# A change to a kernel

A Trainium2 kernel in Tile. Each change is traced through the code before it is run; then its result is given, and at the end why.

## The inputs

From the reference program:

~~~python
kernel_name = 'mk_gps_d1_gnn_r16_cd2c35'
~~~

The reference program's inputs, by name, type and shape:

~~~text
x: float32 [625, 1024]
src: int32 [20000]
dst: int32 [20000]
L0_gnn_W_self0: float32 [1024, 1024]
L0_gnn_W_neigh0: float32 [1024, 1024]
L0_gnn_b0: float32 [1024]
L0_gnn_W_self1: float32 [1024, 1024]
L0_gnn_W_neigh1: float32 [1024, 1024]
L0_gnn_b1: float32 [1024]
L0_mix_Wq: float32 [1024, 1024]
L0_mix_Wk: float32 [1024, 1024]
L0_mix_Wv: float32 [1024, 1024]
L0_mix_Wo: float32 [1024, 1024]
L0_mix_bo: float32 [1024]
L0_ffn_router_w: float32 [1024, 8]
L0_ffn_w1: float32 [8, 1024, 1024]
L0_ffn_w2: float32 [8, 1024, 1024]
L0_ffn_shared_gate_up: float32 [1024, 2048]
L0_ffn_shared_down: float32 [1024, 1024]
L0_ffn_shared_gate_w: float32 [1024, 1]
~~~

## The kernel

This version passes the check below. Parts that the changes do not touch are left out, as marked.

~~~python
from contextlib import ExitStack
import concourse.bass as bass
import concourse.tile as tile
from concourse import mybir
from concourse.bass import ds
from concourse._compat import with_exitstack
from concourse.masks import make_identity
F32 = mybir.dt.float32
F32R = mybir.dt.float32r
F16 = mybir.dt.float16
BF16 = mybir.dt.bfloat16
I32 = mybir.dt.int32
U32 = mybir.dt.uint32
AF = mybir.ActivationFunctionType
ALU = mybir.AluOpType
AX = mybir.AxisListType
N = 625
T = 125
NT = N // T
NP = N + 1
# ... lines 21 to 31 stand in the diff
OVB = 6
ROWS = REG + OVB * 128
# ... lines 34 to 40 stand in the diff
MAGIC = 1.5 * 2.0 ** 23
@with_exitstack
def gps_layer(ctx: ExitStack, tc: tile.TileContext, x, src, dst,
              ws0, wn0, b0, ws1, wn1, b1, wq, wk, wv, wo, bo,
              router_w, w1, w2, sgu, sdown, sgw, out):
    nc = tc.nc
    const = ctx.enter_context(tc.tile_pool(name="const", bufs=1))
    big = ctx.enter_context(tc.tile_pool(name="big", bufs=6))
    wts = ctx.enter_context(tc.tile_pool(name="wts", bufs=3))
    tmp = ctx.enter_context(tc.tile_pool(name="tmp", bufs=5))
    small = ctx.enter_context(tc.tile_pool(name="small", bufs=4))
    psum = ctx.enter_context(tc.tile_pool(name="psum", bufs=8, space=bass.MemoryType.PSUM))
    dram = ctx.enter_context(tc.tile_pool(name="dram", bufs=1, space=bass.MemoryType.DRAM))
    def slot_t(name, dt=F32R):
        t = big.tile([128, KT, NP], dt, name=name, tag="big")
        return t
    def slot_n(name, dt=F32):
        t = big.tile([128, NT, D], dt, name=name, tag="big")
        return t
    def bank(name="ps"):
        return psum.tile([128, 512], F32, name=name, tag="ps")
    def split(srcap, hi, lo, eng=None):
        return (nc.scalar.copy(hi, srcap), (eng or nc.vector).tensor_sub(lo, srcap, hi.bitcast(F32)))
    class Stream:
        def __init__(self, ahead, pair=None):
            self.pair, self.one, self.ready = pair, None, []
# ... lines 67 to 69 left out
        def add(self, ap):
            self.todo.append(ap)
        def load(self, upto):
            while self.loaded < min(upto, len(self.todo), self.stop or upto):
# ... lines 74 to 76 left out
                if self.one is not None:
                    r = self.one
                elif self.more is not None and self.loaded % 2:
                    r = self.more.tile([128, D], F32, name="wmore", tag="wmore", bufs=MORE)
                else:
                    r = wts.tile([128, D], F32, name="wraw", tag="wraw")
# ... lines 83 to 88 left out
        def next(self, eng=None):
            if self.ready:
                return self.ready.pop(0)
            i = self.used
            self.used += 1
            self.load(max(i + self.ahead, i + 1))
            ap = self.todo[i]
            r = self.raw.pop(i)
            if self.pair is not None:
                hi, lo = self.pair[:, i % 2, 0, :], self.pair[:, i % 2, 1, :]
            else:
                hi = wts.tile([128, D], F32R, name="whi", tag="whi")
                lo = wts.tile([128, D], F32R, name="wlo", tag="wlo")
            split(r, hi, lo, eng)
            b = ap.shape[2]
            return (hi.rearrange("p (a b) -> p a b", b=b), lo.rearrange("p (a b) -> p a b", b=b))
# ... lines 105 to 107 left out
    def rows_ap(w, half, u):
        return w.rearrange("(k p) n -> p k n", p=128)[:, 2 * u:2 * u + 2, half * 512:(half + 1) * 512]
    def row_aps(w):
        return [rows_ap(w, half, u) for half in range(2) for u in range(4)]
# ... lines 112 to 114 left out
    def add_ws(w, base=0):
        for o in range(KT):
            st.add(cols_ap(w, base + o))
    def add_ts(w):
        for ap in row_aps(w):
            st.add(ap)
# ... lines 121 to 128 left out
    for o in range(KT):
        st.add(cols_ap(sgu, o))
        st.add(cols_ap(sgu, KT + o))
    def turned_aps(w):
        return [rows_ap(w, half, u) for half, u in TURNED]
    turns, turn_v = None, {}
    def ranked(w, aps, r, i):
        if r not in turn_v:
            turn_v[r] = nc.sync.value_load(turns[0:1, r:r + 1], min_val=0, max_val=NE - 1)
        return aps(w[ds(turn_v[r], 1)].rearrange("e k n -> (e k) n"))[i]
    for r in RANKS:
        for w, aps in ((w1, pair_aps), (w2, row_aps)) if r < WIDE else ((w1, row_aps), (w2, turned_aps)):
            for i in range(8):
                st.add(lambda w=w, aps=aps, r=r, i=i: ranked(w, aps, r, i))
    st.stop = len(st.todo)
    add_ts(sdown)
    def ts_half(xh, xl, accs, first=True, last=True, step=None):
        for u in range(4):
            wh, wl = st.next()
            for t in range(NT):
                c = slice(t * T, (t + 1) * T)
                for k in range(2):
                    kt = 2 * u + k
                    f = first and kt == 0
                    s = last and kt == KT - 1
                    nc.tensor.matmul(accs[t][:T, :], xh[:, kt, c], wh[:, k, :], start=f, stop=False)
                    nc.tensor.matmul(accs[t][:T, :], xh[:, kt, c], wl[:, k, :], start=False, stop=False)
                    nc.tensor.matmul(accs[t][:T, :], xl[:, kt, c], wh[:, k, :], start=False, stop=s)
            if step:
                step(u)
    def ws_tile(xh, xl, accs, parts, last=True, w=None, step=None):
        wh, wl = w or st.next()
        for kt in range(KT):
            for (c0, n), ps in zip(parts, accs):
                c = slice(c0, c0 + n)
                s = last and kt == KT - 1
                nc.tensor.matmul(ps[:, :n], wh[:, kt, :], xh[:, kt, c], start=kt == 0, stop=False)
                nc.tensor.matmul(ps[:, :n], wh[:, kt, :], xl[:, kt, c], start=False, stop=False)
# ... lines 167 to 172 stand in the diff
    nc.vector.memset(warm, 1.0)
# ... lines 174 to 181 stand in the diff
    psw = bank("pswarm")
    for i in range(WARM):
        nc.tensor.matmul(psw, cold[:, :128], cold, start=i == 0, stop=i == WARM - 1)
    mid = edgep.tile([128, 1], F32, name="mid")
    nc.gpsimd.memset(mid, MAGIC)
    def stats(xt, mv, half=None, order=None):
        st6 = half if half is not None else small.tile([128, 2, 6], F32, name="bnst")
        for h in range(2):
            if half is None:
                order(nc.vector.bn_stats(st6[:T, h, :], xt[:, h * 512:(h + 1) * 512]))
        nc.vector.bn_aggr(mv, st6[:T])
    def inv_std(var, y, z, a):
        nc.vector.tensor_scalar(a, var, EPS, None, op0=ALU.add)
# ... lines 195 to 198 left out
        nc.vector.tensor_scalar(z, z, -0.5, 1.5, op0=ALU.mult, op1=ALU.add)
        nc.vector.tensor_mul(y, y, z)
    def normalise(eng, yt, xt, mean, y, z):
        if eng is nc.vector:
            nc.vector.tensor_scalar(yt, xt, mean, y, op0=ALU.subtract, op1=ALU.mult)
        else:
            nc.vector.scalar_tensor_tensor(z, mean, -1.0, y, op0=ALU.mult, op1=ALU.mult)
            nc.scalar.activation(yt, xt, AF.Identity, bias=z, scale=y)
    def by_k(nat):
        return nat.rearrange("p (c k) -> p k c", k=KT)
    def to_t(nat, t, hi, lo, order=None):
        for g in range(2):
            ps = bank("pst").rearrange("p (a b) -> p a b", b=128)
            for k in range(4):
                kt = 4 * g + k
                tr = nc.tensor.transpose(ps[:, k, :T], nat[:, kt], ident[:T, :T])
                if order:
                    order(tr)
            done = split(ps[:, :, :T], hi[:, 4 * g:4 * g + 4, t * T:(t + 1) * T],
                         lo[:, 4 * g:4 * g + 4, t * T:(t + 1) * T])
        return done
    def pad(*tiles):
        for t in tiles:
            nc.vector.memset(t[:, :, N:NP].bitcast(F32), 0.0)
    def recip(dsttile, a, scratch):
        nc.vector.reciprocal(dsttile, a)
        nc.vector.scalar_tensor_tensor(scratch, dsttile, -1.0, a, op0=ALU.mult, op1=ALU.mult)
        nc.vector.tensor_scalar(scratch, scratch, 2.0, None, op0=ALU.add)
# ... lines 227 to 233 stand in the diff
        keep(nc.sync.dma_start(xts[:T, t, :], x[t * T:(t + 1) * T, :]))
# ... lines 235 to 241 stand in the diff
    lnv = const.tile([128, NT, 2], F32, name="lnv")
    lnt = const.tile([128, 3, NT], F32, name="lnt")
    def first_stats(t):
        stats(xts[:T, t, :], lnv[:T, t, :], order=keep)
    def first_norm(a, b):
        inv_std(lnv[:T, a:b, 1], lnt[:T, 0, a:b], lnt[:T, 1, a:b], lnt[:T, 2, a:b])
        y, z = lnt[:T, 0, :], lnt[:T, 1, :]
        nc.vector.scalar_tensor_tensor(z[:, a:b], lnv[:T, a:b, 0], -1.0, y[:, a:b], op0=ALU.mult, op1=ALU.mult)
        for t in range(a, b):
            xt = xts[:T, t, :]
            if t % 2:
                nc.scalar.activation(xt, xt, AF.Identity, bias=z[:, t:t + 1], scale=y[:, t:t + 1])
            else:
# ... lines 255 to 271 stand in the diff
        first_norm(0, 2)
        first_stats(2)
# ... lines 274 to 281 stand in the diff
    def keys_back(o):
        ke = kbuf[:, o % 3, :N]
        for t0, n in ((0, 3), (3, 2)):
            ps = bank("pskt").rearrange("p (a b) -> p a b", b=128)
            for t in range(n):
                nc.tensor.transpose(ps[:T, t, :], ke[:, (t0 + t) * T:(t0 + t + 1) * T], ident)
            nc.scalar.copy(knat[:T, t0:t0 + n, o * 128:(o + 1) * 128], ps[:T, :n, :])
    def keys_exp(o):
        ke = kbuf[:, o % 3, :N]
        mx = small.tile([128, 2], F32, name="mx")
        nc.vector.reduce_max(mx[:, 0:1], ke, axis=AX.X)
        nc.vector.tensor_scalar(mx[:, 1:2], mx[:, 0:1], -1.0, None, op0=ALU.mult)
        nc.scalar.activation(ke, ke, AF.Exp, bias=mx[:, 1:2], accum_out=ksum[:, o:o + 1])
    wks, kps = {}, [None]
    def keys_step(s):
# ... lines 297 to 299 left out
        if s in (0, 2, 4):
            wks[o] = st.next(nc.gpsimd)
        if (o, i, h) == (1, 1, 0):
            wks[3] = st.next(nc.gpsimd)
        if i == 0 and h == 0 and 2 < o < 2 * KT - 1:
            wks[o + 1] = st.next(nc.gpsimd if o < KT else None)
        if h == 0:
            kps[0] = bank("psk")
        wh, wl = wks[o]
        c0, n = ((0, 2 * T), (2 * T, NP - 2 * T))[i] if o < 3 else PARTS[i]
        c, ps = slice(c0, c0 + n), kps[0]
        for kt in range(4 * h, 4 * h + 4):
            nc.tensor.matmul(ps[:, :n], wh[:, kt, :], xnh[:, kt, c], start=kt == 0, stop=False)
            nc.tensor.matmul(ps[:, :n], wh[:, kt, :], xnl[:, kt, c], start=False, stop=False)
            nc.tensor.matmul(ps[:, :n], wl[:, kt, :], xnh[:, kt, c], start=False, stop=kt == KT - 1)
        if h == 1:
            n = min(n, N - c0)
            if o < KT:
                nc.scalar.copy(kbuf[:, o % 3, c0:c0 + n], ps[:, :n])
            else:
                nc.scalar.activation(hself[:, o - KT, c0:c0 + n], ps[:, :n], AF.Identity,
                                     bias=b0t[:, o - KT:o - KT + 1])
    ks = [0]
    def keys_steps(n):
        for _ in range(n):
            k = ks[0]
            ks[0] += 1
            if 8 <= k < 4 * KT + 8 and k % 4 == 0:
                keys_exp((k - 8) // 4)
            if 12 <= k < 4 * KT + 12 and k % 4 == 0:
                keys_back((k - 12) // 4)
            if k < 8 * KT:
                keys_step(k)
    with tc.high_priority():
        keys_steps(4)
        first_stats(3)
        first_stats(4)
        first_norm(2, NT)
        first_turn(2, keep)
# ... lines 339 to 423 stand in the diff
    psb = bank("psb")
# ... lines 425 to 466 stand in the diff
            nc.tensor.transpose(ps[:, t, :T], degs[:T, 2, t0 + t:t0 + t + 1].to_broadcast([T, 128]), ident[:T, :T])
        nc.scalar.copy(dinv[:, t0 * T:(t0 + n) * T].rearrange("p (a b) -> p a b", b=T), ps[:, :n, :T])
    xsd = dram.tile([ROWS, D], F32, name="xsd")
    ysd = dram.tile([ROWS, D], F32, name="ysd")
    zt = const.tile([128, 256], F32, name="zt")
    zrows = [(xsd, r) for r in range(0, ROWS, 256)] + [(ysd, r) for r in range(REG, ROWS, 256)]
    def fill():
        for i, (buf, r) in enumerate(zrows):
            if i:
                nc.gpsimd.memset(zt, 0.0)
            else:
                nc.gpsimd.tensor_scalar(zt, hself[:, 7, :256], 0.0, 0.0, op0=ALU.max, op1=ALU.min)
            nc.gpsimd.dma_start(buf[r:r + 256, :].rearrange("(p a) (c d) -> p (a c) d", p=128, d=256),
                                zt[:, None, :].to_broadcast([128, 8, 256]))
    fill()
    qt = slot_t("qt", F32)
    def queries_back(half, t, q):
        qf = q.rearrange("p h d -> p (h d)")
        pt = bank("psqt").rearrange("p (a b) -> p a b", b=128)
        for k in range(4):
            nc.tensor.transpose(pt[:, k, :T], qf[:T, k * 128:(k + 1) * 128], ident[:T, :T])
        nc.scalar.copy(qt[:, 4 * half:4 * half + 4, t * T:(t + 1) * T], pt[:, :, :T])
    def queries(half, accs):
        for t in range(NT):
            ps = accs[t][:T, :].rearrange("p (h d) -> p h d", d=64)
            q = tmp.tile([128, 8, 64], F32, name="q", tag="tmp")
            qm = small.tile([128, 3, 8], F32, name="qm")
            nc.vector.reduce_max(qm[:T, 0, :], ps, axis=AX.X)
            nc.vector.tensor_tensor(q[:T], ps, qm[:T, 0, :, None].to_broadcast([T, 8, 64]), op=ALU.subtract)
            nc.scalar.activation(q[:T], q[:T], AF.Exp)
            nc.vector.reduce_sum(qm[:T, 0, :], q[:T], axis=AX.X)
            recip(qm[:T, 1, :], qm[:T, 0, :], qm[:T, 2, :])
# ... lines 499 to 522 stand in the diff
    for half in range(2):
        accs = [bank("psv") for _ in range(NT)]
        ts_half(xnh, xnl, accs, step=lambda u: values_step(half, u))
        vnat = vnat or slot_n("vnat")
        for t in range(NT):
            (nc.scalar.copy if t % 2 else nc.vector.tensor_copy)(
# ... lines 529 to 535 stand in the diff
        for t in range(NT):
            c = slice(o * 128, (o + 1) * 128)
            nc.tensor.matmul(ps[:, :128], knat[:T, t, c], vnat[:T, t, c], start=t == 0, stop=t == NT - 1)
        for h in range(2):
            r = slice(h * 64, (h + 1) * 64)
            nc.vector.tensor_scalar(cbd[r, o, r], ps[r, r], krs[r, o:o + 1], None, op0=ALU.mult)
    aoh, aol = slot_t("aoh"), slot_t("aol")
    for o in range(KT):
        for c0, n in PARTS:
            n = min(n, N - c0)
            ps = bank("psa")
            nc.tensor.matmul(ps[:, :n], cbd[:, o, :], qt[:, o, c0:c0 + n], start=True, stop=True)
            split(ps[:, :n], aoh[:, o, c0:c0 + n], aol[:, o, c0:c0 + n])
    bsums = big.tile([128, 2, D], F32, name="bsums", tag="big")
    bsum = bsums[:, 0, :]
    nc.gpsimd.dma_start(bsum[:T], b1[None, :].to_broadcast([T, D]))
    nc.gpsimd.dma_start(bsums[:T, 1, :], bo[None, :].to_broadcast([T, D]))
    nc.gpsimd.tensor_add(bsum[:T], bsum[:T], bsums[:T, 1, :])
    accd = dram.tile([N, D], F32, name="accd")
    for half in range(2):
        hs = slice(half * 512, (half + 1) * 512)
        accs = [bank("pso") for _ in range(NT)]
        ts_half(aoh, aol, accs)
        for t in range(NT):
            xr = tmp.tile([128, 512], F32, name="xr", tag="tmp")
            nc.gpsimd.dma_start(xr[:T], x[t * T:(t + 1) * T, hs])
            nc.gpsimd.tensor_add(xr[:T], xr[:T], bsum[:T, hs])
            nc.vector.tensor_add(xr[:T], accs[t][:T, :], xr[:T])
            nc.gpsimd.dma_start(accd[t * T:(t + 1) * T, hs], xr[:T])
    def neighbours(xh, xl, gh, gl):
        for half in range(2):
            hs = slice(half * 512, (half + 1) * 512)
            accs = [bank("psg") for _ in range(NT)]
            ts_half(xh, xl, accs)
            for t in range(NT):
# ... lines 571 to 582 stand in the diff
        nc.vector.scalar_tensor_tensor(htl[:, o, :N], hr[:, :N], 0.0, hth[:, o, :N].bitcast(F32),
                                       op0=ALU.max, op1=ALU.subtract)
    hrs = None
    for group in ((0, 1, 2), (3, 4, 5), (6, 7)):
        accs = {o: [bank("psag") for _ in PARTS] for o in group}
        def part(o, s, g, a, start=False, stop=False):
            for (c0, n), ps in zip(PARTS, accs[o]):
                nc.tensor.matmul(ps[:, :n], g[:T, s, o * 128:(o + 1) * 128], a[:T, s, c0:c0 + n],
                                 start=start, stop=stop)
        for o in group:
            part(o, 0, g0h, ath, start=True)
# ... lines 594 to 604 stand in the diff
            for (c0, n), ps in zip(PARTS, accs[o]):
                c = slice(c0, min(c0 + n, N))
                nc.vector.tensor_mul(hr[:, c], ps[:, :min(n, N - c0)], dinv[:, c])
            nc.vector.tensor_add(hr[:, :N], hr[:, :N], hself[:, o, :N])
            nc.scalar.activation(hth[:, o, :N], hr[:, :N], AF.Relu)
# ... lines 610 to 613 left out
    g1h, g1l = slot_n("g1h", F32R), slot_n("g1l", F32R)
    neighbours(hth, htl, g1h, g1l)
    x2 = slot_n("x2")
    for half in range(2):
        hs = slice(half * 512, (half + 1) * 512)
        accs = [bank("psx") for _ in range(NT)]
        ts_half(hth, htl, accs)
# ... lines 621 to 626 stand in the diff
            to_t(by_k(xfn[:T, t, :]), t, xfh, xfl, tc.keep_in_program_order)
    def last_mean(group, before=(), after={}):
        accs = {t: [bank("psm") for _ in range(2)] for t in group}
        def mean(t, s, a, g, start=False, stop=False):
            for h in range(2):
                nc.tensor.matmul(accs[t][h][:T, :], a[:T, s, t * T:(t + 1) * T], g[:T, s, h * 512:(h + 1) * 512],
                                 start=start, stop=stop)
        for t in group:
            mean(t, 0, ath, g1h, start=True)
# ... lines 636 to 647 stand in the diff
                xh = x2[:T, t, h * 512:(h + 1) * 512]
                nc.vector.scalar_tensor_tensor(xh, accs[t][h][:T, :], degs[:T, 2, t:t + 1], xh,
                                               op0=ALU.mult, op1=ALU.add)
                nc.vector.bn_stats(xst[:T, t, h, :], xh)
            last_norm(t)
            turn(after.get(t, ()))
    xfh, xfl, xfn = slot_t("xfh"), slot_t("xfl"), slot_n("xfn")
    pad(xfh, xfl)
    def last_norm(t):
        stats(None, lnv[:T, t, :], xst[:, t])
        y, z, a = (lnt[:T, i, t:t + 1] for i in range(3))
        inv_std(lnv[:T, t, 1:2], y, z, a)
        normalise(nc.scalar if t < NT - 1 else nc.vector, by_k(xfn[:T, t, :]),
# ... lines 661 to 666 stand in the diff
    nc.gpsimd.memset(rwf, 0.0)
    nc.gpsimd.dma_start(rwf[:, :, 0:NE], router_w.rearrange("(k p) e -> p k e", p=128))
    nc.gpsimd.dma_start(rwf[:, :, NE:NE + 1], sgw.rearrange("(k p) e -> p k e", p=128))
    rwp = late.tile([128, KT, 2, 10], F32R, name="rwp")
    rwz = late.tile([128, KT, 2, 10], F32R, name="rwz")
    split(rwf, rwp[:, :, 0, :], rwp[:, :, 1, :])
    nc.gpsimd.memset(rwz.bitcast(F32), 0.0)
    nc.gpsimd.tensor_copy(rwz[:, :, 0, :], rwp[:, :, 0, :].bitcast(F32))
    lgt = late.tile([20, NP], F32, name="lgt")
    def logits():
        for c0, n in PARTS:
            ps = bank("psr")
            c = slice(c0, c0 + n)
# ... lines 680 to 683 left out
    SPARTS = ((0, 3 * T - 1), (3 * T - 1, NP - 3 * T + 1))
    def shared_mul(o, g, u):
        for i, (c0, n) in enumerate(SPARTS):
            n = min(n, N - c0)
            sx = tmp.tile([128, 3 * T], F32, name="sgt", tag="tmp")
            nc.scalar.activation(sx[:, :n], g[i][:, :n], AF.Silu)
            nc.vector.tensor_mul(sx[:, :n], sx[:, :n], u[i][:, :n])
            split(sx[:, :n], sth[:, o, c0:c0 + n], stl[:, o, c0:c0 + n])
    wg, wu = st.next(), st.next()
    ga, up = [bank("psga")], [bank("psup")]
    ws_tile(xfh, xfl, ga, SPARTS[:1], w=wg)
    turn((3,))
    ws_tile(xfh, xfl, up, SPARTS[:1], w=wu)
    to_t(by_k(xfn[:T, 4, :]), 4, xfh, xfl)
    ga.append(bank("psga"))
    up.append(bank("psup"))
# ... lines 700 to 705 left out
    nc.gpsimd.iota(it8, pattern=[[1, NE]], base=0, channel_multiplier=0,
                   allow_small_or_imprecise_dtypes=True)
    onesb = late.tile([128, 128], BF16, name="onesb")
    nc.vector.memset(onesb, 1.0)
    before = late.tile([128, 128], BF16, name="before")
    jp = late.tile([128, 128], F32, name="jp")
    nc.gpsimd.iota(jp, pattern=[[1, 128]], base=0, channel_multiplier=-1,
                   allow_small_or_imprecise_dtypes=True)
    nc.vector.tensor_scalar(before, jp, 0.0, None, op0=ALU.is_gt)
    def rt(name, *shape, dt=F32):
        return late.tile([128, *shape], dt, name=name)
    bc = lambda ap, n: ap[:, :, None].to_broadcast([T, NT, n])
    b8 = lambda ap: ap[:, None, :].to_broadcast([T, NT, NE])
# ... lines 719 to 723 left out
    def expert_load(row, blocks):
        xb = late.tile([128, 2, D], F32, name="xb")
        if blocks == 1:
            after_scatters(nc.gpsimd.dma_start(xb[:, 0, :], xsd[ds(row, 128), :]))
        else:
            for q in range(4):
                after_scatters(nc.gpsimd.dma_start(
                    xb[q * 32:(q + 1) * 32].rearrange("r b f -> r (b f)").rearrange("r (t f) -> r t f", f=256),
                    xsd[ds(row, 256), q * 256:(q + 1) * 256].rearrange("(t r) f -> r t f", r=32)))
        return xb
    def expert_in(xb, blocks):
        xs = big.tile([128, 2, KT, 128 * blocks], F32R, name="xs", tag="big")
        if blocks == 1:
            for g in range(2):
                ps = bank("psxt").rearrange("p (a b) -> p a b", b=128)
                for k in range(4):
                    nc.tensor.transpose(ps[:, k, :], by_k(xb[:, 0, :])[:, 4 * g + k], ident)
                split(ps, xs[:, 0, 4 * g:4 * g + 4, :], xs[:, 1, 4 * g:4 * g + 4, :])
        else:
            for b in range(2):
                rows = xb[:, b, :].rearrange("p (t c k) -> p t k c", k=KT, c=32)
                for g in range(2):
                    k = slice(4 * g, 4 * g + 4)
                    raw = tmp.tile([128, 4, 128], F32, name="raw", tag="tmp")
                    tc.keep_in_program_order(nc.vector.transpose(
                        raw.rearrange("p k (t r) -> p t k r", r=32), rows[:, :, k]))
                    split(raw, xs[:, 0, k, b * 128:(b + 1) * 128], xs[:, 1, k, b * 128:(b + 1) * 128], nc.gpsimd)
# ... lines 751 to 755 left out
    r8 = lambda ap, n=T: ap[:, None, :].to_broadcast([n, NE, NE])
    c8 = lambda ap, n=T: ap[:, :, None].to_broadcast([n, NE, NE])
    turns = rt("turns", NE, dt=I32)
    for o in range(1, KT):
        if o == 2:
            lg, lgl = rt("lg", NT, 10), rt("lgl", NT, 10)
            pst = bank("pslt").rearrange("p (t e) -> p t e", e=32)
            for t in range(NT):
                nc.tensor.transpose(pst[:T, t, :20], lgt[:20, t * T:(t + 1) * T], ident[:20, :20])
            nc.scalar.copy(lgl[:T], pst[:T, :NT, 10:20])
# ... lines 766 to 768 left out
            nc.vector.reduce_max(pm[:T], lg[:T, :, :NE], axis=AX.X)
            nc.vector.tensor_tensor(prob[:T], lg[:T, :, :NE], bc(pm[:T], NE), op=ALU.subtract)
            nc.scalar.activation(prob[:T], prob[:T], AF.Exp)
            nc.vector.reduce_sum(pm[:T], prob[:T], axis=AX.X)
            recip(pq[:T], pm[:T], pscr[:T])
            nc.vector.tensor_tensor(prob[:T], prob[:T], bc(pq[:T], NE), op=ALU.mult)
# ... lines 775 to 786 left out
            hot = rt("hot", NT, NE, dt=BF16)
            nc.vector.tensor_add(hot[:T], oh[0][:T], oh[1][:T])
        if o == 3:
# ... lines 790 to 805 left out
            base, cap = rt("base", NE), rt("cap", NE)
# ... lines 807 to 878 left out
        for half in range(2):
# ... lines 880 to 887 left out
        for b, acc in enumerate(accs):
# ... lines 889 to 897 left out
    def expert_narrow(row, xs, nxt, between=None):
        he = big.tile([128, 2, KT, 128], F32R, name="he", tag="big")
        s = [None, None]
        def turn(g):
# ... lines 902 to 905 left out
        for half in range(2):
            acc = bank("pse")
# ... lines 908 to 912 left out
            s[half] = tmp.tile([128, 512], F32, name="set", tag="tmp")
            nc.scalar.activation(s[half], acc, AF.Silu)
        r = between() if between else None
        accs = [bank("psy") for _ in range(2)]
        for i, (half, u) in enumerate(TURNED):
# ... lines 918 to 921 left out
        for half in range(2):
# ... lines 923 to 938 left out
    with tc.If(n_over > 0):
        with tc.For_i(0, n_over, 1) as j:
            ej = nc.values_load(oi[0:1, ds(j, 1)], min_val=0, max_val=NE - 1)
            row = REG + j * 128
# ... lines 943 to 956 left out
    for half in range(2):
        hs = slice(half * 512, (half + 1) * 512)
        accs = [bank("psz") for _ in range(NT)]
# ... lines 960 to 991 left out
~~~

## The check

Each version is built for the chip and then run in the instruction-level simulator with its race detector on. The run must end, and the outputs must be finite and agree with the reference within bounds. A version can fail by a data race, a semaphore race, a deadlock, NaN or inf, wrong values, a read of memory that it has not written, or a refusal by the build. The simulator fills memory that was never written with NaN and refuses most reads of bytes that still belong to an earlier tile. Tile gives a tile its slot at its first write; tiles of one tag take their slots in the order in which the code first writes them, while other ready work may be reordered; a deadlock over slots is found when the kernel is built.

## Change 1, to the kernel above

~~~diff
--- before.py
+++ after.py
@@ -21,11 +21,11 @@
 D = 1024
 KT = D // 128
 E = 20000
-SUB = 5
-NSUB = E // (T * SUB)
-GS = 6
-NG = -(-NSUB // GS)
+NG = 10
+CH = E // (T * NG)
+WIN = 128
 HW = 313
+RING = 22
 NE = 8
 WIDE = 6
 REG = 128 * (NE + WIDE)
@@ -34,7 +34,6 @@
 TURNED = [(half, 2 * g + u) for g in range(2) for half in range(2) for u in range(2)]
 RANKS = (0, 1, 2, 6, 3, 4, 5, 7)
 WARM = 20
-SW = 2
 MORE = 3
 PARTS = ((0, 314), (314, 312))
 EPS = 1e-5
@@ -167,6 +166,8 @@
                 nc.tensor.matmul(ps[:, :n], wl[:, kt, :], xh[:, kt, c], start=False, stop=s)
             if step:
                 step()
+    at_ctx = ExitStack()
+    atp = at_ctx.enter_context(tc.tile_pool(name="atp", bufs=1))
     edge_ctx = ExitStack()
     edgep = edge_ctx.enter_context(tc.tile_pool(name="edgep", bufs=1))
     warm = const.tile([1, 1], F32, name="warm")
@@ -174,8 +175,8 @@
     nc.scalar.activation(warm, warm, AF.Sqrt)
     ident = const.tile([128, 128], F32, name="ident")
     make_identity(nc, ident)
-    iota = edgep.tile([128, N], F16, name="iota")
-    nc.gpsimd.iota(iota, pattern=[[1, N]], base=0, channel_multiplier=0,
+    iota = edgep.tile([128, NP], F16, name="iota")
+    nc.gpsimd.iota(iota, pattern=[[1, NP]], base=0, channel_multiplier=0,
                    allow_small_or_imprecise_dtypes=True)
     cold = edgep.tile([128, 512], BF16, name="cold")
     nc.vector.memset(cold, 0.0)
@@ -227,7 +228,7 @@
         nc.vector.tensor_mul(dsttile, dsttile, scratch)
     xnh, xnl = slot_t("xnh"), slot_t("xnl")
     pad(xnh, xnl)
-    ei = big.tile([128, 2, SUB * T], I32, name="ei", tag="big")
+    ei = big.tile([128, 2, CH * T], I32, name="ei", tag="big")
     xts = big.tile([128, NT, D], F32, name="xts", tag="big")
     keep = tc.keep_in_program_order
     def load_x(t):
@@ -235,7 +236,7 @@
     for t in range(2):
         load_x(t)
     for i, e in enumerate((src, dst)):
-        keep(nc.sync.dma_start(ei[:NSUB, i, :], e.rearrange("(p c) -> p c", p=NSUB)))
+        keep(nc.sync.dma_start(ei[:NG, i, :], e.rearrange("(p c) -> p c", p=NG)))
     st.load(1)
     for t in range(2, NT):
         load_x(t)
@@ -255,17 +256,18 @@
                 nc.vector.tensor_scalar(xt, xt, lnv[:T, t, 0:1], y[:, t:t + 1], op0=ALU.subtract, op1=ALU.mult)
     def first_turn(t, order=None):
         return to_t(xts[:T, t, :].rearrange("p (k c) -> p k c", c=128), t, xnh, xnl, order)
-    edges = big.tile([128, 4, SUB * T], F32, name="edges", tag="big")
-    nc.scalar.copy(edges[:NSUB, 0:2, :], ei[:NSUB])
-    edt = edgep.tile([128, 2 * SUB, NSUB], F32, name="edt")
-    sval = edgep.tile([128, SUB, NSUB], F32, name="sval")
-    nval = edgep.tile([128, SUB, NSUB], F32, name="nval")
-    pse = bank("psed").rearrange("p (a b) -> p a b", b=NSUB)
-    for i in range(2 * SUB):
-        nc.tensor.transpose(pse[:T, i, :], edges[:NSUB, i // SUB, (i % SUB) * T:(i % SUB + 1) * T],
-                            ident[:NSUB, :NSUB])
-    nc.scalar.copy(edt[:T], pse[:T, :2 * SUB, :])
-    esrc, edst = edt[:T, :SUB, :], edt[:T, SUB:, :]
+    edges = big.tile([128, 2, CH * T], F32, name="edges", tag="big")
+    nc.scalar.copy(edges[:NG], ei[:NG])
+    edt = edgep.tile([128, 2 * CH, NG], F32, name="edt")
+    pse = bank("psed")[:, :2 * CH * NG].rearrange("p (a b) -> p a b", b=NG)
+    for i in range(2 * CH):
+        nc.tensor.transpose(pse[:T, i, :], edges[:NG, i // CH, (i % CH) * T:(i % CH + 1) * T], ident[:NG, :NG])
+    nc.scalar.copy(edt[:T], pse[:T])
+    esrc, edst = edt[:T, :CH, :], edt[:T, CH:, :]
+    psf = bank("psf")
+    nc.tensor.transpose(psf[:, :NG], edges[:NG, 1, 0:1].to_broadcast([NG, 128]), ident[:NG, :NG])
+    first_dst = edgep.tile([128, NG], F32, name="first_dst")
+    nc.scalar.copy(first_dst, psf[:, :NG])
     with tc.high_priority():
         for t in range(2):
             first_stats(t)
@@ -274,8 +276,8 @@
         for t in range(2):
             first_turn(t)
     shared = big.tile([128, 8 * NP], F32, name="shared", tag="big")
-    araw = shared[:, :NT * NP].rearrange("p (j s) -> p j s", s=NP)
-    kbuf = shared[:, NT * NP:].rearrange("p (i s) -> p i s", s=NP)
+    cnts = shared[:, :NG * NP // 2].bitcast(F16).rearrange("p (g s) -> p g s", s=NP)
+    kbuf = shared[:, 5 * NP:].rearrange("p (i s) -> p i s", s=NP)
     ksum = const.tile([128, KT], F32, name="ksum")
     krs = const.tile([128, KT], F32, name="krs")
     kscr = const.tile([128, KT], F32, name="kscr")
@@ -339,85 +341,54 @@
         keys_steps(2)
         first_turn(3, keep)
         last = first_turn(4, keep)
-    ext = const.tile([32, 8], F32, name="ext")
-    keep(nc.vector.reduce_max(ext[:NSUB, 0:1], edges[:NSUB, 1, :], axis=AX.X))
-    keep(nc.vector.tensor_reduce(ext[:NSUB, 1:2], edges[:NSUB, 1, :], axis=AX.X, op=ALU.min))
-    nc.vector.tensor_scalar(ext[:NSUB, 2:4], ext[:NSUB, 0:2], float(T), None, op0=ALU.is_ge)
-    for j in range(2, NT):
-        nc.vector.scalar_tensor_tensor(ext[:NSUB, 2:4], ext[:NSUB, 0:2], float(j * T), ext[:NSUB, 2:4],
-                                       op0=ALU.is_ge, op1=ALU.add)
-    hi, lo, gap, one = (ext[:NSUB, c:c + 1] for c in (2, 3, 4, 5))
-    nc.vector.tensor_sub(gap, hi, lo)
-    nc.vector.tensor_scalar(one, gap, 1.0, float(NT), op0=ALU.is_ge, op1=ALU.mult)
-    nc.vector.tensor_scalar(gap, gap, 2.0, float(2 * NT - 1), op0=ALU.is_ge, op1=ALU.mult)
-    nc.vector.scalar_tensor_tensor(one, one, lo, gap, op0=ALU.add, op1=ALU.max)
-    keep(nc.gpsimd.tensor_scalar(sval[:T], esrc, float(HW), None, op0=ALU.is_ge))
-    keep(nc.gpsimd.tensor_scalar(nval[:T], sval[:T], -float(HW), None, op0=ALU.mult))
-    keep(nc.gpsimd.tensor_add(esrc, esrc, nval[:T]))
-    keep(nc.gpsimd.tensor_scalar(sval[:T], sval[:T], 4095.0, 1.0, op0=ALU.mult, op1=ALU.add))
-    nsrc = edgep.tile([128, SUB, NSUB], F32, name="nsrc")
-    keep(nc.gpsimd.tensor_scalar(nsrc[:T], esrc, -1.0, None, op0=ALU.mult))
-    keep(nc.gpsimd.tensor_scalar(nval[:T], sval[:T], -1.0, None, op0=ALU.mult))
-    zeros = edgep.tile([128, 128], F16, name="zeros")
-    start = edgep.tile([128, HW], F16, name="start")
-    nc.gpsimd.memset(zeros, 0.0)
-    nc.gpsimd.memset(start, -16.0)
-    onesh = edgep.tile([128, 128], F16, name="onesh")
-    nc.gpsimd.memset(onesh, 1.0)
+    packed = edgep.tile([128, CH, NG], F32, name="packed")
+    second = edgep.tile([128, CH, NG], F32, name="second")
+    keep(nc.gpsimd.tensor_scalar(packed[:T], esrc, float(HW), None, op0=ALU.is_ge))
+    keep(nc.gpsimd.tensor_scalar(second[:T], packed[:T], -float(HW), None, op0=ALU.mult))
+    keep(nc.gpsimd.tensor_add(esrc, esrc, second[:T]))
+    keep(nc.gpsimd.tensor_scalar(packed[:T], packed[:T], 4095.0, 1.0, op0=ALU.mult, op1=ALU.add))
+    keep(nc.gpsimd.tensor_sub(edst, edst, first_dst[:T, None, :].to_broadcast([T, CH, NG])))
+    row = edgep.tile([128, 1], F32, name="row")
+    keep(nc.gpsimd.iota(row, pattern=[[0, 1]], base=0, channel_multiplier=1, allow_small_or_imprecise_dtypes=True))
+    wdst = edgep.tile([128, NG], F32, name="wdst")
+    keep(nc.gpsimd.tensor_scalar(wdst, first_dst, row, None, op0=ALU.add))
+    hot = big.tile([128, RING, WIN + HW + 1], F16, name="hot", tag="big")
+    spread_to = edgep.tile([128, NG, NP], F16, name="spread_to")
+    def one_hot(h, dcol, i, g):
+        nc.vector.tensor_scalar(h[:T, :WIN], iota[:T, :WIN], dcol[:, i, g:g + 1], None, op0=ALU.is_equal)
+        nc.vector.tensor_scalar(h[:T, WIN:WIN + HW], iota[:T, :HW], esrc[:, i, g:g + 1], packed[:T, i, g:g + 1],
+                                op0=ALU.is_equal, op1=ALU.mult)
+    def count(ps, h, i):
+        nc.tensor.matmul(ps[:, :HW], h[:T, :WIN], h[:T, WIN:WIN + HW], start=i == 0, stop=i == CH - 1)
+    def unpack(ps, low, high):
+        ct = edgep.tile([128, HW], F32, name="ct", bufs=2)
+        nc.scalar.activation(ct, ps[:, :HW], AF.Identity, bias=mid, scale=2.0 ** -12)
+        nc.vector.tensor_scalar(high, ct, MAGIC, None, op0=ALU.subtract)
+        nc.vector.scalar_tensor_tensor(low, high, -4096.0, ps[:, :HW], op0=ALU.mult, op1=ALU.add)
+    def counts(g):
+        return cnts[:, g, :HW], cnts[:, g, HW:]
+    pa, made, counted = [None], [0], [0]
+    def one_hots(n):
+        for _ in range(n):
+            c = made[0]
+            if c < NG * CH:
+                made[0] += 1
+                one_hot(hot[:, c % RING, :], edst, c % CH, c // CH)
+    def count_chunks(n):
+        for _ in range(n):
+            c = counted[0]
+            if c == NG * CH:
+                return
+            counted[0] += 1
+            g, i = c // CH, c % CH
+            if i == 0:
+                pa[0] = bank("pa")
+            count(pa[0], hot[:, c % RING, :], i)
+            if i == CH - 1:
+                unpack(pa[0], *counts(g))
+                nc.vector.tensor_scalar(spread_to[:, g, :], iota, wdst[:, g:g + 1], None, op0=ALU.is_equal)
     with tc.high_priority():
-        keys_steps(5)
-        psl = bank("pssel")
-        keep(nc.tensor.transpose(psl[:1, :NSUB], ext[:NSUB, 5:6], ident[:NSUB, :NSUB]))
-        sel = const.tile([1, NSUB], I32, name="sel")
-        nc.vector.tensor_copy(sel, psl[:1, :NSUB])
-        keys_steps(1)
-    hotb = big.tile([128, 2 * SUB, N + HW], F16, name="hotb", tag="big")
-    hotc = edgep.tile([128, SUB, N + HW], F16, name="hotc")
-    pa = []
-    def hot(u, i):
-        if u % 3 == 2:
-            return hotc[:T, i, :]
-        return hotb[:T, u % 3 * SUB + i, :]
-    def one_hots(u):
-        for i in range(SUB):
-            ohd, ohs = hot(u, i)[:, :N], hot(u, i)[:, N:]
-            nc.vector.tensor_scalar(ohd, iota[:T], edst[:, i, u:u + 1], None, op0=ALU.is_equal)
-            v = sval[:T, i, u:u + 1]
-            if u > 1 and i in (2, 4):
-                ab = edgep.tile([128, HW], F16, name="ab", bufs=4)
-                nc.scalar.activation(ab[:T], iota[:T, :HW], AF.Abs, bias=nsrc[:T, i, u:u + 1])
-                nc.scalar.activation(ohs, ab[:T], AF.Relu, bias=v, scale=nval[:T, i, u:u + 1])
-            else:
-                eng = nc.gpsimd if u > 2 and i == 1 and u % 2 else nc.vector
-                eng.tensor_scalar(ohs, iota[:T, :HW], esrc[:, i, u:u + 1], v, op0=ALU.is_equal, op1=ALU.mult)
-    def count(u):
-        if u % GS == 0:
-            pa[:] = [bank("pa") for _ in range(NT)]
-            for j in range(NT):
-                nc.tensor.matmul(pa[j][:T, 511:], zeros[:T, :T], start[:T, :1], start=True, stop=False)
-        v = nc.tensor.value_load(sel[0:1, u:u + 1], min_val=0, max_val=2 * NT - 1)
-        for arm in tc.Switch({mybir.EngineType.PE: v}, 2 * NT):
-            for i in range(SUB):
-                h = hot(u, i)
-                for j in (arm,) if arm < NT else (arm - NT, arm - NT + 1) if arm < 2 * NT - 1 else range(NT):
-                    nc.tensor.matmul(pa[j][:T, :HW], h[:, j * T:(j + 1) * T], h[:, N:], start=False, stop=False)
-        if u % GS == GS - 1 or u == NSUB - 1:
-            for j in range(NT):
-                nc.tensor.matmul(pa[j][:T, :HW], onesh[:T, :T], start[:T], start=False, stop=True)
-            for j in range(NT):
-                ct = edgep.tile([128, 2, HW], F32, name="ct", bufs=4)
-                c1, c0 = ct[:T, 0, :], ct[:T, 1, :]
-                nc.scalar.activation(c1, pa[j][:T, :HW], AF.Identity, bias=mid[:T], scale=2.0 ** -12)
-                a0, a1 = araw[:T, j, :HW], araw[:T, j, HW:NP]
-                if u < GS:
-                    nc.vector.tensor_scalar(a1, c1, MAGIC, None, op0=ALU.subtract)
-                    nc.vector.tensor_scalar(c0, a1, -4096.0, 16.0 * T * NG, op0=ALU.mult, op1=ALU.add)
-                    nc.vector.tensor_add(a0, c0, pa[j][:T, :HW])
-                else:
-                    nc.vector.tensor_scalar(c1, c1, MAGIC, None, op0=ALU.subtract)
-                    nc.vector.scalar_tensor_tensor(c0, c1, -4096.0, pa[j][:T, :HW], op0=ALU.mult, op1=ALU.add)
-                    nc.gpsimd.tensor_add(a0, a0, c0)
-                    nc.gpsimd.tensor_add(a1, a1, c1)
+        keys_steps(6)
     b0n = const.tile([KT, 128], F32, name="b0n")
     nc.gpsimd.dma_start(b0n, b0.rearrange("(k p) -> k p", p=128))
     b0t = const.tile([128, KT], F32, name="b0t")
@@ -425,42 +396,91 @@
     nc.tensor.transpose(psb[:, :KT], b0n, ident[:KT, :KT])
     nc.vector.tensor_copy(b0t, psb[:, :KT])
     with tc.issue_after(last[0].ins), tc.issue_after(last[1].ins):
-        for u in range(3):
-            one_hots(u)
+        one_hots(RING - 4)
     knat = slot_n("knat")
     hself = slot_t("hself", F32)
-    for u in range(NSUB):
-        if 2 < u + 2 < NSUB:
-            one_hots(u + 2)
-        keys_steps(((1,1,2,2,1,1) if u < GS else (4, 2, 1, 1, 1, 1))[u % GS])
-        count(u)
     while ks[0] < 8 * KT:
         keys_steps(1)
-    edge_ctx.close()
-    at_ctx = ExitStack()
-    atp = at_ctx.enter_context(tc.tile_pool(name="atp", bufs=1))
+        one_hots(4)
+        count_chunks(4)
     ath = atp.tile([128, NT, NP], F32R, name="ath")
-    atl = atp.tile([128, NT, NP], F32R, name="atl")
     degs = const.tile([128, 4, NT], F32, name="degs")
-    def degrees():
-        for j in range(NT):
-            nc.vector.reduce_sum(degs[:T, 0, j:j + 1], araw[:T, j, :N], axis=AX.X)
+    two = const.tile([128, 2], F32R, name="two")
+    nc.vector.memset(two.bitcast(F32), 1.0)
+    def spread(s):
+        for c0 in (0, HW):
+            ps = bank("psat")
+            for g in range(NG):
+                nc.tensor.matmul(ps[:T, :HW], cnts[:, g, s * T:(s + 1) * T], spread_to[:, g, c0:c0 + HW],
+                                 start=g == 0, stop=g == NG - 1)
+            nc.scalar.copy(ath[:T, s, c0:c0 + HW], ps[:T, :HW])
+    def inverse_degrees():
         nc.vector.tensor_scalar(degs[:T, 1, :], degs[:T, 0, :], 1.0, None, op0=ALU.max)
         recip(degs[:T, 2, :], degs[:T, 1, :], degs[:T, 3, :])
-        nc.vector.reduce_max(degs[:T, 3, 0:1], degs[:T, 0, :], axis=AX.X)
-    many = const.tile([1, 1], I32, name="many")
-    dinv = const.tile([128, NP], F32, name="dinv")
-    def adjacency(j, s0, n):
-        ps = bank("psat").rearrange("p (a b) -> p a b", b=128)
-        for s in range(n):
-            nc.tensor.transpose(ps[:T, s, :T], araw[:T, j, (s0 + s) * T:(s0 + s + 1) * T], ident[:T, :T])
-        c = slice(j * T, (j + 1) * T)
-        split(ps[:T, :n, :T], ath[:T, s0:s0 + n, c], atl[:T, s0:s0 + n, c])
-    def most():
-        ps = bank("psdm")
-        nc.tensor.transpose(ps[:1, :T], degs[:T, 3, 0:1], ident[:T, :T])
-        nc.vector.reduce_max(degs[:1, 3, 1:2], ps[:1, :T], axis=AX.X)
-        nc.vector.tensor_scalar(many, degs[:1, 3, 1:2], 4096.0, None, op0=ALU.is_ge)
+    def degrees():
+        ps = bank("psdg")
+        for t in range(NT):
+            for s in range(NT):
+                nc.tensor.matmul(ps[:T, 2 * t:2 * t + 2], ath[:T, s, t * T:(t + 1) * T], two[:T],
+                                 start=s == 0, stop=s == NT - 1)
+        nc.vector.tensor_copy(degs[:T, 0, :], ps[:T, :2 * NT].rearrange("p (t k) -> p t k", k=2)[:, :, 0])
+        inverse_degrees()
+    rare = const.tile([1, 1], I32, name="rare")
+    def look():
+        nc.vector.reduce_sum(degs[:T, 3, 0:1], degs[:T, 0, :], axis=AX.X)
+        nc.vector.reduce_max(degs[:T, 3, 1:2], degs[:T, 0, :], axis=AX.X)
+        ps = bank("psdm").rearrange("p (a b) -> p a b", b=128)
+        for k in range(2):
+            nc.tensor.transpose(ps[:1, k, :T], degs[:T, 3, k:k + 1], ident[:T, :T])
+        few = const.tile([1, 2], F32, name="few")
+        nc.vector.reduce_sum(few[:, 0:1], ps[:1, 0, :T], axis=AX.X)
+        nc.vector.reduce_max(few[:, 1:2], ps[:1, 1, :T], axis=AX.X)
+        nc.vector.tensor_scalar(few[:, 0:1], few[:, 0:1], float(E), None, op0=ALU.is_lt)
+        nc.vector.scalar_tensor_tensor(rare, few[:, 1:2], 4096.0, few[:, 0:1], op0=ALU.is_ge, op1=ALU.add)
+    ard = dram.tile([NT * WIN, NP], F32, name="ard")
+    atd = dram.tile([N, NP], F32R, name="atd")
+    def recount():
+        acc = tmp.tile([128, NP], F32, name="acc", tag="tmp")
+        sep = tmp.tile([128, 2, HW], F32, name="sep", tag="tmp")
+        nc.vector.tensor_tensor(edst, edst, first_dst[:T, None, :].to_broadcast([T, CH, NG]), op=ALU.add)
+        with tc.For_i(0, NT, 1) as r:
+            nc.vector.memset(acc, 0.0)
+            for g in range(NG):
+                ps = bank("pa")
+                for i in range(CH):
+                    h = tmp.tile([128, WIN + HW + 1], F16, name="hrare", tag="tmp")
+                    one_hot(h, edst, i, g)
+                    count(ps, h, i)
+                unpack(ps, sep[:, 0, :], sep[:, 1, :])
+                nc.vector.tensor_add(acc, acc, sep.rearrange("p a s -> p (a s)"))
+            nc.gpsimd.dma_start(ard[ds(r * WIN, WIN), :], acc)
+            nc.vector.tensor_scalar(edst, edst, float(WIN), None, op0=ALU.subtract)
+        for j in range(NT):
+            aj = tmp.tile([128, NP], F32, name="aj", tag="tmp")
+            nc.gpsimd.dma_start(aj[:T], ard[j * T:(j + 1) * T, :])
+            for s0, n in ((0, 3), (3, 2)):
+                ps = bank("psat").rearrange("p (a b) -> p a b", b=128)
+                for s in range(n):
+                    nc.tensor.transpose(ps[:T, s, :T], aj[:T, (s0 + s) * T:(s0 + s + 1) * T], ident[:T, :T])
+                c = slice(j * T, (j + 1) * T)
+                al = tmp.tile([128, 3, T], F32R, name="al", tag="tmp")
+                split(ps[:T, :n, :T], ath[:T, s0:s0 + n, c], al[:T, :n, :])
+                for s in range(n):
+                    nc.gpsimd.dma_start(atd[(s0 + s) * T:(s0 + s + 1) * T, c], al[:T, s, :])
+        for t in range(NT):
+            pt = bank("psdt")
+            for s in range(NT):
+                al = tmp.tile([128, T + 1], F32R, name="al", tag="tmp")
+                nc.gpsimd.dma_start(al[:T, :T], atd[s * T:(s + 1) * T, t * T:(t + 1) * T])
+                nc.tensor.matmul(pt[:T, :2], ath[:T, s, t * T:(t + 1) * T], two[:T], start=s == 0, stop=False)
+                nc.tensor.matmul(pt[:T, :2], al[:T, :T], two[:T], start=False, stop=s == NT - 1)
+            nc.vector.tensor_copy(degs[:T, 0, t:t + 1], pt[:T, 0:1])
+        inverse_degrees()
+    def low_part(s):
+        al = tmp.tile([128, NP], F32R, name="al", tag="tmp")
+        nc.gpsimd.dma_start(al[:T, :N], atd[s * T:(s + 1) * T, :N])
+        nc.vector.memset(al[:T, N:NP].bitcast(F32), 0.0)
+        return al
     def inverse(t0, n):
         ps = bank("psd").rearrange("p (a b) -> p a b", b=128)
         for t in range(n):
@@ -499,24 +519,31 @@
             nc.vector.tensor_tensor(q[:T], q[:T], qm[:T, 1, :, None].to_broadcast([T, 8, 64]), op=ALU.mult)
             yield half, t, q
     accs = [bank("psq") for _ in range(NT)]
-    ts_half(xnh, xnl, accs)
+    ts_half(xnh, xnl, accs, step=lambda u: [spread(s) for s in ((0,), (1,), (2,), (3, 4))[u]])
     back = iter(list(queries(0, accs)))
+    def queries_step(u):
+        for a in (next(back, None), next(back, None)):
+            if a:
+                queries_back(*a)
+        if u == 0:
+            degrees()
+        elif u == 1:
+            look()
     accs = [bank("psq") for _ in range(NT)]
-    ts_half(xnh, xnl, accs, step=lambda u: [queries_back(*a) for a in (next(back, None), next(back, None)) if a])
+    ts_half(xnh, xnl, accs, step=queries_step)
+    rare_v = nc.values_load(rare[0:1, 0:1], min_val=0, max_val=2)
+    with tc.If(rare_v > 0, preferred_fallthrough_block=False):
+        recount()
+    edge_ctx.close()
     back = iter(list(queries(1, accs)))
-    degrees()
-    for a in (ath, atl):
-        nc.gpsimd.memset(a[:T, :, N:NP].bitcast(F32), 0.0)
-    turn = [(j, s0, n) for j in range(NT) for s0, n in ((0, 3), (3, 2))]
+    mid_ctx = ExitStack()
+    midp = mid_ctx.enter_context(tc.tile_pool(name="midp", bufs=1))
+    dinv = midp.tile([128, NP], F32, name="dinv")
     def values_step(half, u):
         if half == 0:
             for a in (next(back, None), next(back, None)):
                 if a:
                     queries_back(*a)
-            for a in turn[4 * u:4 * u + 4]:
-                adjacency(*a)
-        elif u == 1:
-            most()
         elif u > 1:
             inverse(*((0, 3), (3, 2))[u - 2])
     vnat = None
@@ -529,7 +556,7 @@
                 vnat[:T, t, half * 512:(half + 1) * 512], accs[t][:T, :])
     recip(krs, ksum, kscr)
     nc.vector.tensor_scalar(krs, krs, 0.125, None, op0=ALU.mult)
-    cbd = const.tile([128, KT, 128], F32, name="cbd")
+    cbd = midp.tile([128, KT, 128], F32, name="cbd")
     nc.gpsimd.memset(cbd, 0.0)
     for o in range(KT):
         ps = bank("psc")
@@ -571,12 +598,18 @@
                 split(accs[t][:T, :], gh[:T, t, hs], gl[:T, t, hs])
     g0h, g0l = slot_n("g0h", F32R), slot_n("g0l", F32R)
     neighbours(xnh, xnl, g0h, g0l)
-    many_v = nc.tensor.value_load(many[0:1, 0:1], min_val=0, max_val=1)
-    def lows(emit, both):
-        for arm in tc.Switch({mybir.EngineType.PE: many_v}, 2):
-            both()
-            if arm:
-                emit()
+    with tc.If(rare_v > 0, preferred_fallthrough_block=False):
+        for s in range(NT):
+            al = low_part(s)
+            for o in range(KT):
+                for c0, n in PARTS:
+                    ps = bank("pslo")
+                    c = slice(c0, min(c0 + n, N))
+                    nc.tensor.matmul(ps[:, :n], g0h[:T, s, o * 128:(o + 1) * 128], al[:T, c0:c0 + n],
+                                     start=True, stop=True)
+                    lt = tmp.tile([128, NP], F32, name="lt", tag="tmp")
+                    nc.vector.tensor_mul(lt[:, c], ps[:, :min(n, N - c0)], dinv[:, c])
+                    nc.vector.tensor_add(hself[:, o, c], hself[:, o, c], lt[:, c])
     hth, htl = slot_t("hth"), slot_t("htl")
     pad(hth, htl)
     def hidden_low(o, hr):
@@ -594,11 +627,6 @@
         for o in group:
             part(o, 0, g0l, ath)
             for s in range(1, NT):
-                if (o, s) == (group[0], SW):
-                    lows(lambda: [part(i, j, g0h, atl) for i in group for j in range(NT)],
-                         lambda: [part(o, j, g, ath) for j in range(1, SW) for g in (g0h, g0l)])
-                if o == group[0] and s < SW:
-                    continue
                 part(o, s, g0h, ath)
                 part(o, s, g0l, ath, stop=s == NT - 1)
             hr = tmp.tile([128, NP], F32, name="hr", tag="tmp")
@@ -621,6 +649,16 @@
         for t in range(NT):
             nc.gpsimd.dma_start(x2[:T, t, hs], accd[t * T:(t + 1) * T, hs])
             nc.vector.tensor_add(x2[:T, t, hs], accs[t][:T, :], x2[:T, t, hs])
+    with tc.If(rare_v > 0, preferred_fallthrough_block=False):
+        for s in range(NT):
+            al = low_part(s)
+            for t in range(NT):
+                for half in range(2):
+                    hs = slice(half * 512, (half + 1) * 512)
+                    ps = bank("pslo")
+                    nc.tensor.matmul(ps[:T, :], al[:T, t * T:(t + 1) * T], g1h[:T, s, hs], start=True, stop=True)
+                    nc.vector.scalar_tensor_tensor(x2[:T, t, hs], ps[:T, :], degs[:T, 2, t:t + 1], x2[:T, t, hs],
+                                                   op0=ALU.mult, op1=ALU.add)
     xst = const.tile([128, NT, 2, 6], F32, name="xst")
     def turn(tiles):
         for t in tiles:
@@ -636,12 +674,8 @@
         for t in group:
             mean(t, 0, ath, g1l)
             for s in range(1, NT):
-                if (t, s) == (group[0], SW):
-                    lows(lambda: [mean(i, j, atl, g1h) for i in group for j in range(NT)],
-                         lambda: [mean(t, j, ath, g) for j in range(1, SW) for g in (g1h, g1l)])
+                if (t, s) == (group[0], 2):
                     turn(before)
-                if t == group[0] and s < SW:
-                    continue
                 mean(t, s, ath, g1h)
                 mean(t, s, ath, g1l, stop=s == NT - 1)
             for h in range(2):
@@ -661,6 +695,7 @@
                   x2[:T, t, :].rearrange("p (k c) -> p k c", k=KT), lnv[:T, t, 0:1], y, z)
     last_mean((0, 1, 2))
     last_mean((3, 4), (0,), {3: (1, 2)})
+    mid_ctx.close()
     at_ctx.close()
     late = ctx.enter_context(tc.tile_pool(name="late", bufs=1))
     rwf = late.tile([128, KT, 10], F32, name="rwf")
~~~

### Trace

1. The diff, hunk by hunk.
 - Constants: NG=10, CH=20000/(125·10)=16, WIN=128, RING=22. SUB, NSUB, GS and SW go.
 - `atp` opens before `edgep`. `iota` grows to NP columns.
 - `ei` and `edges` become [128,2,2000]. `edt` is [128,32,10]. New `psf` and `first_dst`.
 - `shared` is split into F16 `cnts` and `kbuf`.
 - `ext`/`sel`, the Switch and `hotb`/`hotc` go. In come `packed`, `wdst`, a ring `hot` and `spread_to`.
 - The count loop merges with the key loop. New `ath` via `spread`, `degrees`, `look`, `recount`, `low_part`; `atl` goes.
 - Query steps call `spread`, `degrees` and `look`. `edge_ctx` closes later, and `midp` holds `dinv` and `cbd`.
 - Three `tc.If(rare_v > 0, ...)` blocks replace `lows`, and the skip of `s < SW` goes.

2. Edge layout. `pse` uses 2·16·10=320 columns of 512, one bank. Transpose i=0 reads edges[:10,0,0:125], i=17 reads edges[:10,1,125:250], i=31 reads edges[:10,1,1875:2000]; all 2000 columns are filled by the copy from `ei`. `psf[:, :NG]` comes from a [10,128] stride-0 input, giving 128 partitions; `first_dst` is written on all of them. The subtraction on `edst` comes after and does not alter `edges`.

3. Slots of tag big. Largest tile is `xts`, 20480 B; `ei` and `edges` are 16000, `shared` 8·626·4=20032, `hot` 22·442·2=19448. No slot grows. First writes: xnh, xnl, xts, ei, edges, shared fill six. `hot` needs ei, which ends at the copy into `edges`. `knat` and `hself` need xts and edges, which end at the turns and the transposes. `qt` needs `hot`, which ends at the last count. `vnat` needs `shared`, which ends at the last `spread`, in the first query half. Nothing in that chain waits on a later tile.

4. Does the ring overwrite a one-hot not yet counted? 18 are made first. Trip n makes up to 18+4n, then counts up to 4n. Trip 1: made 22, slots 18..21, none reused. Trip 2: chunks 22..25 land in slots 0..3, whose chunks 0..3 were counted in trip 1. Generally the newest is 4n+17, displacing 4n−5, and 4(n−1) chunks are counted. Trip 40 counts the 160th. The key steps already issued are 4+2+6=12, so 64−12=52 trips run: enough. The matmul reads precede the overwrites in program order, which Tile tracks.

5. Counting arithmetic. `packed` is 1 or 4096, exact in F16. A group has 2000 edges, so the sum is at most 8,192,000, below 2^24. `ct` rounds ps/4096; the low count is at most 2000, so its fraction stays below 0.5 and `high` is right. `low` = −4096·high + ps is exact, and both fit F16 (integers to 2048). VectorE takes one PSUM input here, which the Trainium skill's PSUM page allows. `mid` is memset on all 128 partitions, as `bias=mid` now needs.

6. `cnts` bytes: 10·626/2=3130 F32 words = 5·NP, so as F16 it is 6260 = 10·626 and `kbuf` begins exactly behind it with three NP rows. Group g writes columns 0..312 and 313..625 on 128 partitions, so all is written before `spread`. The bitcast changes element size on the last, contiguous dim; byte extents agree.

7. `spread`: lhsT [128,125], rhs [128,313], for c0=0 and 313, both F16. Column 625 of `ath`: `spread_to` may be 1 where wdst=625, but that window row holds no edge, since destinations end at 624. It becomes 0, so the removed memset of the pad is replaced. `iota` with 626 columns is read in full only here and is written in full; values to 625 are exact in F16.

8. PSUM. In the first query half five `psq` banks are held, and `psat` takes the other three in turn, each freed by a ScalarE copy; u=3 needs four in sequence. Second half: `psqt`, `psdg`, `psdm` likewise. In `degrees`, each t starts a group in the same bank with start at s=0, clearing bits of the whole bank. The groups run one after another, and the Trainium skill's PSUM page says the clear leaves data, so earlier columns survive. The F32R moving width is 2.

9. Does `tmp` deadlock? Five `q` tiles fill it; `queries_back` drains 2, 2, 1 over u=0..2. `recount` follows the second half, so acc, sep and three `hrare` fit; banks left are 3 beside the live `psq`. All of its new tiles are at most 2504 B, the size of `hr`. Closes.

10. Space. Old edge pool about 28.5 KB (hotc 9380, ct 10016, ab 2504, rest) with dinv and cbd 6600 in const. New: edgep about 20 KB (spread_to 12520, ct 2504, iota 1252, edt, packed, second, cold) plus ath 12520, with dinv and cbd moved out. About 32.5 against 35.1 KB: smaller. Later atp+midp is 19.1 KB against 25 plus 6.6. Pools close in LIFO order: edgep, then midp, then atp.

11. Is the window path right when it misses? A destination outside its 128 window is uncounted, so the degree sum falls under E and `rare`≥1. `recount` restores `edst` by adding `first_dst`, then subtracts 128 per trip; five trips cover 0..639. `ard` has 640 rows, all written by r=0..4. `atd` is written for columns 0..624, exactly those `low_part` reads, and it zeroes column 625. `ath` column 625 keeps its 0. The edge tiles that `recount` needs live in `edgep`, which closes afterwards.

12. Corrections for the low part: `dinv` is filled in values half 1, u=2,3, before the first If; the second adds degs-scaled products to a complete `x2`. Removing the skip makes s run 1..4 with the stop at s=4, and s=0 starts, so each group is whole.

13. Names: `hot`, `row` and `turn` are rebound only after the last use of the earlier meaning. `rare` is I32, written before `values_load`. `preferred_fallthrough_block` is a keyword the printed lines do not define; no finding can rest on it.

14. Forecast: no fault is found. The riskiest new access is the ring rewrite of `hot`, closed by `one_hots(4)` against `count_chunks(4)` after `one_hots(RING - 4)`; next is the live F16 view in `shared`, closed by its byte split. What remains is builder behaviour on the new conditional block and the size-changing bitcast. The version should pass.

Verdict before the run: it passes the check (chance of passing: 73 in 100).

### Result

The version deadlocked.

~~~text
DeadlockException: Deadlock detected!
Tile pa_2497 (needed by I-2480, BassTileConditionalBlock from kernel.py::535) is waiting for a slot of tag 'ps' of pool 'psum' (bufs=8); only 5 of that tag's slots are held (by psq_2245, psq_2246, psq_2247, psq_2248, psq_2249), but this control-flow block can't start until as many are free as its body uses.
Tile qm_3460 (needed by I-3461, InstTensorReduce from kernel.py::514) is waiting for a slot of tag 'qm' (without tag= or offset=, a tile's tag is its name) of pool 'small' (bufs=4); all of that tag's slots are held by qm_3416, qm_3427, qm_3438, qm_3449.
Tile whi_3619 (needed by I-3621, InstTensorCopy from kernel.py::62) is waiting for a slot of tag 'whi' (without tag= or offset=, a tile's tag is its name) of pool 'wts' (bufs=3); all of that tag's slots are held by whi_3481, whi_3529, whi_3577.
Tile wraw_3664 (needed by I-3665, InstDMACopy from kernel.py::83) is waiting for a slot of tag 'wraw' (without tag= or offset=, a tile's tag is its name) of pool 'wts' (bufs=3); all of that tag's slots are held by wraw_3527, wraw_3575, wraw_3617.
If the tiles on a line above must be live at the same time, raise bufs= for their tag or give some of them another tag.
  line 1022, in kernel: with _tile.TileContext(nc) as tc:
~~~

## Trying a fix

The first line concerns the block at line 535, `tc.If(rare_v > 0, ...)` around `recount()`. It waits for `ps` slots for its body, of which `pa_2497` is named, and five `psq` tiles hold slots. Those are the accumulators of the second query half. Their readers, `queries(1, accs)`, come after the block. `q` there shares tag `tmp` with `recount`'s tiles, so it queues behind the block; four `qm` tiles then stay open and `qm_3460` waits. The `whi_3619` and `wraw_3664` lines are the weight stream stalled behind that. Step 9 counted three spare banks, but the body's ten `pa` tiles alone exceed them. The inserted `If` set it off. A repair must end both `psq` and `q` before the block; moving `queries` alone would leave five `q` tiles filling `tmp`. At the other two `If`s the accumulators are already read.

~~~diff
--- before.py
+++ after.py
@@ -532,18 +532,15 @@
     accs = [bank("psq") for _ in range(NT)]
     ts_half(xnh, xnl, accs, step=queries_step)
+    for a in queries(1, accs):
+        queries_back(*a)
     rare_v = nc.values_load(rare[0:1, 0:1], min_val=0, max_val=2)
     with tc.If(rare_v > 0, preferred_fallthrough_block=False):
         recount()
     edge_ctx.close()
-    back = iter(list(queries(1, accs)))
     mid_ctx = ExitStack()
     midp = mid_ctx.enter_context(tc.tile_pool(name="midp", bufs=1))
     dinv = midp.tile([128, NP], F32, name="dinv")
     def values_step(half, u):
-        if half == 0:
-            for a in (next(back, None), next(back, None)):
-                if a:
-                    queries_back(*a)
-        elif u > 1:
+        if half and u > 1:
             inverse(*((0, 3), (3, 2))[u - 2])
     vnat = None
~~~

Each `psq` is read by its softmax and each `q` by its transposes before the block, so all eight `ps` and five `tmp` slots can come free. The five `psqt` banks fit in the three spare ones as copies free them. The first half's `q` tiles are drained by u=2. The remaining risk is a fault that the deadlock hid: the nested `For_i` with `acc`, `sep` and `hrare` on `tmp`, pool space, or the F16 view of `shared`. A pass is more likely than not. Chance of passing: 70 in 100.

The patched version passed the check.

The pass confirms that the cycle is gone, though the patched version was not run on a chip. The patch cures it: the accumulators and `q` end before the block, and all three blocks stay. It gives up interleaving the second half's `queries_back` with the first `values_step` half. "The body's ten `pa` tiles alone exceed them" counts tiles, not slots needed; the message prints no need. That moving `queries` alone falls short was not run. Another tag for `q`, which would take it out of the `tmp` queue behind the block, was not tried either, so "must end both" is stricter than the runs show.

## Why change 1 failed

The message gives the rule: a block with runtime control flow starts only when the slots that the tiles allocated in its body use are free, so straight-line rotation through the spare ones does not count. A release whose reader must wait behind the block cannot supply them: here the subtraction that reads `psq` writes `q`, whose `tmp` slot comes after the block's. Before the change, `queries(1, accs)` followed its half with no block between, and the `Switch` arms allocated no tile.

On a chip. The build stops while the instructions are being ordered, so no program exists and nothing reaches a chip.

The trace in hindsight. Step 9 failed: "`recount` follows the second half, so acc, sep and three `hrare` fit; banks left are 3 beside the live `psq`." It found the decisive number, then assumed that `recount` could rotate its banks through those slots as straight-line code does. Whether a conditional block takes its slots as a whole was not checked, nor who frees `psq`, which the printed order shows.

The earlier kernel gave a hint: `pa[:] = [bank("pa") for _ in range(NT)]` precedes its `tc.Switch`, and neither the arms there nor those of `lows` allocate a tile. Their bodies asked for no free slot on entry.

Step 14 ranked the `hot` ring and the F16 view as the main risks; the ring counts of step 4 and the bytes of step 6 recount correctly, and the patched version passes with both unchanged. Step 13 treated the block only as an unknown keyword, and step 14 left "builder behaviour on the new conditional block" open without tracing it. Step 14's "no fault is found" did not cover that block.

To carry over. When a change puts a Tile conditional block that allocates tiles between the writers and the readers of live tiles, count the slots free at its entry against the body's use of each tag, and check that no release depends on a tile ordered behind the block.
